# A change to a kernel

A Trainium2 kernel in raw Bass. Each change is traced through the code before it is run; then its result is given, and at the end why.

## The inputs

From the reference program:

~~~python
kernel_name = 'mk_flamingo_gated_d1_seqx_r4_073d47'
~~~

The reference program's inputs, by name, type and shape:

~~~text
x: float32 [32, 128, 256]
ctx_1024: float32 [32, 128, 256]
g_xattn: float32 [1]
g_ffn: float32 [1]
L0_xattn_igate_w: float32 [8, 768]
L0_xattn_igate_b: float32 [8]
L0_xattn_fgate_w: float32 [8, 768]
L0_xattn_fgate_b: float32 [8]
L0_xattn_ln_scale: float32 [256]
L0_ffn_wg: float32 [256, 8]
L0_ffn_w1: float32 [8, 256, 1024]
L0_ffn_b1: float32 [8, 1024]
L0_ffn_w2: float32 [8, 1024, 256]
L0_ffn_b2: float32 [8, 256]
~~~

## The kernel

This version passes the check below. Parts that the changes do not touch are left out, as marked.

~~~python
from contextlib import ExitStack
import concourse.bass as bass
from concourse import mybir
F32 = mybir.dt.float32
F32R = mybir.dt.float32r
BF16 = mybir.dt.bfloat16
I32 = mybir.dt.int32
U32 = mybir.dt.uint32
ALU = mybir.AluOpType
ACT = mybir.ActivationFunctionType
AX_X = mybir.AxisListType.X
P = 128
# ... lines 13 to 17 left out
def flamingo_block(nc, x, ctx_in, g_xattn, g_ffn, igate_w, igate_b, fgate_w, fgate_b, ln_scale,
                   wg, w1, b1, w2, b2, out):
    B, S, D = x.shape
    HEADS = igate_w.shape[0]
    DH = D // HEADS
    DC = D // P
    E, _, HID = w1.shape
    HC = HID // P
    TOP = 2
    N = B * S
    CAP = -(-TOP * N // E)
    assert out.shape[0] == N + CAP
    assert S == P and HEADS * DH == D and CAP % P == 0 and B % 16 == 0
    GB = 4
    GROUPS = B // GB
    GW = GB * S
# ... lines 34 to 37 left out
    VW = DH + 1
    VWIN = 3 * VW
    LPAD = 96
    SLOT_TILES = CAP // P
    W = E * SLOT_TILES
# ... lines 43 to 47 left out
    a_dram = nc.dram_tensor("a_scratch", [B, HEADS, PARTS, S], BF16, kind="Internal").ap()
    m_dram = nc.dram_tensor("m_scratch", [PARTS, B, HEADS, S], BF16, kind="Internal").ap()
    xn_dram = nc.dram_tensor("xn_scratch", [N, D + E], F32, kind="Internal").ap()
    x_rows = x.rearrange("b s d -> (b s) d")
    ctx_rows = ctx_in.rearrange("b s d -> (b s) d")
    with ExitStack() as keep:
        def sb(name, shape, dt=F32, stack=keep):
            return stack.enter_context(nc.sbuf_tensor(name, shape, dt))
        def sem(name):
            return keep.enter_context(nc.semaphore(name))
        ident = sb("ident", [P, P])
# ... lines 59 to 62 left out
        w_raw2 = sb("w_raw2", [P, HC, D])
        b1_rows = sb("b1_rows", [E * HC, P])
        b1_cols = sb("b1_cols", [P, E * HC])
        b2_all = sb("b2_all", [P, E, D])
        gx = sb("gx", [P, 2])
        tanh_g = sb("tanh_g", [P, 2])
        logits = sb("logits", [P, B, E])
# ... lines 70 to 82 left out
        qT = sb("qT", [P, DC, N], stack=att)
        kT = sb("kT", [P, DC, N], stack=att)
        cell = ExitStack()
        q_rows = sb("q_rows", [P, 2, GB, D], stack=cell)
# ... lines 87 to 90 left out
        gate_rows = sb("gate_rows", [2 * HEADS, 3 * D], stack=cell)
# ... lines 92 to 96 left out
        PW = PAIR_TILES * S
        ig_p = sb("ig_p", [P, PAIR_TILES, S], stack=cell)
        fg_p = sb("fg_p", [P, PAIR_TILES, S], stack=cell)
        fa = sb("fa", [P, PW], stack=cell)
        fe = sb("fe", [P, PW], stack=cell)
        fl = sb("fl", [P, PW], stack=cell)
        logf = sb("logf", [P, PW], stack=cell)
        cs = sb("cs", [P, PW], stack=cell)
        av = sb("av", [P, PW], stack=cell)
        mv = sb("mv", [P, PW], stack=cell)
        msum = sb("msum", [P, PW], stack=cell)
        nm = sb("nm", [P, PW], stack=cell)
        res1 = sb("res1", [P, 2, PW], stack=cell)
        negm = sb("negm", [P, PW], stack=cell)
        parts = sb("parts", [P, 2, PARTS, PW], BF16, stack=cell)
        ones_row = sb("ones_row", [P, S], stack=cell)
        zero_row = sb("zero_row", [P, S], stack=cell)
        nmT = sb("nmT", [P, B * HEADS], stack=cell)
        mask_bf = sb("mask_bf", [P, 4, S], BF16, stack=cell)
# ... lines 116 to 122 stand in the diff
        den = sb("den", [P, 2, HEADS], stack=cell)
        den2 = sb("den2", [P, 2, HEADS], stack=cell)
        rden = sb("rden", [P, 2, HEADS], stack=cell)
        hn = sb("hn", [P, 2, HEADS, DH], stack=cell)
        h_st = sb("h_st", [P, 2, 6], stack=cell)
        h_mv = sb("h_mv", [P, 2, 2], stack=cell)
        h_var = sb("h_var", [P, 1], stack=cell)
        h_rstd = sb("h_rstd", [P, 2, 1], stack=cell)
        h_sc = sb("h_sc", [P, 2, D], stack=cell)
        ls = sb("ls", [P, D], stack=cell)
        ls_t = sb("ls_t", [P, D], stack=cell)
        x_st = sb("x_st", [P, 6], stack=cell)
        x_mv = sb("x_mv", [P, 2, 2], stack=cell)
        x_var = sb("x_var", [P, 1], stack=cell)
        x_rstd = sb("x_rstd", [P, 2, 1], stack=cell)
        x_bias = sb("x_bias", [P, 2, 1], stack=cell)
        xnT = sb("xnT", [P, DC, S], stack=cell)
        wg_sb = sb("wg_sb", [P, DC, E], stack=cell)
        wg_pad = sb("wg_pad", [P, DC, LPAD // E, E], stack=cell)
        gates_only = ExitStack()
        x_in = sb("x_in", [P, 2, GB, D], stack=gates_only)
        c_in = sb("c_in", [P, 2, GB, D], stack=gates_only)
        gates_only.close()
        x_c = sb("x_c", [P, 4, D], stack=cell)
        c_c = sb("c_c", [P, 4, D], stack=cell)
        x1 = sb("x1", [P, 4, D], stack=cell)
        xn = sb("xn", [P, 4, D], stack=cell)
# ... lines 150 to 173 left out
        before = rt("before", [P, TOP, E, B])
        after = rt("after", [P, E, B])
# ... lines 176 to 196 left out
        w2h = sb("w2h", [P, 2, HC, D], F32R)
        w2l = sb("w2l", [P, 2, HC, D], F32R)
        xg = sb("xg", [P, 2, UT, D + E])
# ... lines 200 to 207 left out
        y_b = sb("y_b", [P, 2, UT, D])
        y_w = sb("y_w", [P, 2, UT, D])
        ps = keep.enter_context(nc.psum_tensor("ps", [P, 8, 512], F32))
# ... lines 211 to 230 left out
        gate_done = sem("gate_done")
# ... lines 232 to 239 left out
        const_v = sem("const_v")
        pe_ld = [sem("pe_ld0"), sem("pe_ld1")]
# ... lines 242 to 246 left out
        exp_done = sem("exp_done")
# ... lines 248 to 262 left out
        xnT_done = sem("xnT_done")
        lg_ps = sem("lg_ps")
        lg_done = sem("lg_done")
        x1_st = [sem("x1_st0"), sem("x1_st1")]
        xn_st = [sem("xn_st0"), sem("xn_st1")]
        dump_st = sem("dump_st")
# ... lines 269 to 292 left out
        ix_done = sem("ix_done")
        xg_ld = [sem("xg_ld0"), sem("xg_ld1")]
        xT_ps = sem("xT_ps")
        xh_done = sem("xh_done")
        xl_done = sem("xl_done")
        g1_ps = sem("g1_ps")
        gelu_done = sem("gelu_done")
        hh_done = sem("hh_done")
        hl_done = sem("hl_done")
        y_ps = sem("y_ps")
        yb_done = sem("yb_done")
        yw_done = sem("yw_done")
        six_done = sem("six_done")
        y_st = sem("y_st")
        MISC = 6
# ... lines 308 to 314 stand in the diff
        def last_use(m):
            return 3 if m >= 3 else m + HC - max(n for n in range(HC) if n % 3 == m)
        def live(step, n):
            return not isinstance(step, int) or 0 <= step < n
        block = keep.enter_context(nc.Block())
        @block.sync
        def _(sp):
            def load_group(g, k):
                if not isinstance(g, int) or g >= 2:
                    sp.wait_ge(kT_ps, 2 * (g - 1))
                    sp.sem_inc(waited, 1)
                sp.dma_start(c_in[:, k], ctx_rows[bass.ds(g * GW, GW)].rearrange("(b p) d -> p b d", p=P)).then_inc(c_ld[k], 16)
                if not isinstance(g, int) or g >= 2:
                    sp.wait_ge(q_done, 4 * (g - 1))
                    sp.sem_inc(waited, 1)
                sp.dma_start(x_in[:, k], x_rows[bass.ds(g * GW, GW)].rearrange("(b p) d -> p b d", p=P)).then_inc(x_ld[k], 16)
            load_group(0, 0)
            sp.dma_start(gate_rows[0:HEADS, :], igate_w).then_inc(gw_ld, 16)
            sp.dma_start(gate_rows[HEADS:2 * HEADS, :], fgate_w).then_inc(gw_ld, 16)
            sp.dma_start(b1_rows[:], b1.rearrange("e (m p) -> (e m) p", p=P)).then_inc(gw_ld, 16)
            load_group(1, 1)
            sp.dma_start(gate_b[0:HEADS, :], igate_b.rearrange("(h a) -> h a", a=1)).then_inc(misc_ld, 16)
            sp.dma_start(gate_b[HEADS:2 * HEADS, :], fgate_b.rearrange("(h a) -> h a", a=1)).then_inc(misc_ld, 16)
            sp.dma_start(ls[:], ln_scale.rearrange("(a d) -> a d", a=1).broadcast_to([P, D])).then_inc(misc_ld, 16)
            sp.dma_start(gx[:, 0:1], g_xattn.rearrange("(a d) -> a d", a=1).broadcast_to([P, 1])).then_inc(misc_ld, 16)
            sp.dma_start(gx[:, 1:2], g_ffn.rearrange("(a d) -> a d", a=1).broadcast_to([P, 1])).then_inc(misc_ld, 16)
            sp.dma_start(wg_sb[:], wg.rearrange("(c p) e -> p c e", p=P)).then_inc(misc_ld, 16)
            load_group(2, 0)
            load_group(3, 1)
            for g in range(4, GROUPS):
                load_group(g, g % 2)
# ... lines 346 to 352 stand in the diff
                    sp.wait_ge(gate_st[k], 16 * (t + 1) * GROUPS // (2 * PAIR_TILES))
                sp.dma_start(fg_p[:, t], pairs[t * BT:(t + 1) * BT, HEADS:2 * HEADS]).then_inc(pair_ld[t], 16)
                sp.dma_start(ig_p[:, t], pairs[t * BT:(t + 1) * BT, 0:HEADS]).then_inc(pair_ld[t], 16)
            def store_parts(t):
                ts = slice(t * S, (t + 1) * S)
                sp.wait_ge(sc_v[t], A_SPLIT)
                sp.dma_start(a_dram[t * BT:(t + 1) * BT].rearrange("b h j s -> (b h) j s"), parts[:, 0, :, ts]).then_inc(part_st[t], 16)
                sp.wait_ge(sc_v[t], M_SPLIT)
                sp.dma_start(m_dram[:, t * BT:(t + 1) * BT].rearrange("j b h s -> (b h) j s"), parts[:, 1, :, ts]).then_inc(part_st[t], 16)
            def load_qk(i, r):
                pair, t = 2 * i + r, r % 2
                if later(pair, 2):
# ... lines 365 to 373 stand in the diff
                sp.dma_start(z_lhs[PARTS:PARTS + KA, slots],
                             a_dram[bass.ds(2 * pair, 2)].rearrange("b h j s -> (h j) b s")).then_inc(pe_ld[t], 16)
                sp.dma_start(z_rhs[0:PARTS, slots],
                             m_dram[:, bass.ds(2 * pair, 2)].rearrange("j b h s -> j b (h s)")).then_inc(pe_ld[t], 16)
            def pair_rows(rows, pair):
                return rows[bass.ds(2 * pair * S, 2 * S)].rearrange("(b p) d -> p b d", p=P)
            def load_c(i, r):
                pair, t = 2 * i + r, r % 2
                if later(pair, 2):
                    sp.wait_ge(v_ready, 2 * pair - 2)
                sp.dma_start(c_c[:, 2 * t:2 * t + 2], pair_rows(ctx_rows, pair)).then_inc(cc_ld[t], 16)
            def load_x(i, r):
                pair, t = 2 * i + r, r % 2
                if later(pair, 2):
                    sp.wait_ge(x1_done, 2 * pair - 2)
                sp.dma_start(x_c[:, 2 * t:2 * t + 2], pair_rows(x_rows, pair)).then_inc(xc_ld[t], 16)
            def store_rows(i, r):
# ... lines 391 to 394 left out
                sp.dma_start(pair_rows(xn_dram, pair)[:, :, 0:D], xn[:, 2 * t:2 * t + 2]).then_inc(xn_st[t], 16)
            load_gates(0)
            sp.wait_ge(dump_st, 16)
# ... lines 398 to 403 left out
            sp.wait_ge(q_done, GB * GROUPS)
            sp.wait_ge(kT_ps, DC * GROUPS)
# ... lines 406 to 411 left out
            sp.wait_ge(qT_done, GROUPS)
            sp.wait_ge(kT_done, DC * GROUPS)
# ... lines 414 to 419 left out
            sp.dma_start(b2_all[:], b2.rearrange("(a e) d -> a e d", a=1).broadcast_to([P, E, D])).then_inc(w_ld, 16)
# ... lines 421 to 432 left out
            sp.dma_start(xn_dram[:, D:D + E].rearrange("(b p) e -> p b e", p=P), gw_all[:]).then_inc(gw_st, 16)
            with sp.Fori(1, E) as e:
# ... lines 435 to 437 left out
                sp.dma_start(w_raw1[:], w1[bass.ds(e, 1)].rearrange("e (c p) h -> p (e c) h", p=P)).then_inc(w_ld, 16)
                sp.wait_ge(w2h_done, e)
                sp.wait_ge(w2l_done, e)
                sp.dma_start(w_raw2[:], w2[bass.ds(e, 1)].rearrange("e (k p) d -> p (e k) d", p=P)).then_inc(w_ld, 16)
            sp.wait_ge(y_st, 16 * E * SLOT_TILES)
        @block.gpsimd
        def _(pool):
            nc.gpsimd.memset(ident[:], 0.0).then_inc(rt_c, 1)
            nc.gpsimd.memset(later_bf[:], 0.0).then_inc(rt_c, 1)
            pool.wait_ge(rt_c, 2)
            nc.gpsimd.affine_select(out=ident[:], in_=ident[:], compare_op=ALU.not_equal, fill=1.0, base=0,
# ... lines 449 to 466 left out
            nc.gpsimd.tensor_copy(ident_bf[:], ident[:]).then_inc(const_ready, 1)
# ... lines 468 to 471 left out
            nc.gpsimd.affine_select(out=mask_bf[:], in_=mask_bf[:], compare_op=ALU.is_ge, fill=MASKED, base=0,
                                    pattern=[[0, 4], [1, S]], channel_multiplier=-1).then_inc(const_ready, 1)
            nc.gpsimd.memset(z_lhs[0:PARTS], 1.0).then_inc(const_ready, 1)
            for g in range(2, 4):
                group_rstd(g, g % 2)
                for j in range(PARTS):
                    if (j < 2) == (g == 2):
                        pool.wait_ge(rt_c, 5 + j)
                        nc.gpsimd.affine_select(out=z_rhs[:, 0].rearrange("p (h s) -> p h s", h=HEADS),
                                                in_=z_rhs[:, 0].rearrange("p (h s) -> p h s", h=HEADS),
                                                compare_op=ALU.not_equal, fill=1.0, base=-(PARTS + j),
                                                pattern=[[-PARTS, HEADS], [0, S]], channel_multiplier=1).then_inc(rt_c, 1)
            with pool.Fori(2, GROUPS // 2) as i:
# ... lines 485 to 490 left out
            for e in range(E):
                nc.gpsimd.memset(rank[:, :, e:e + 1], float(E - e)).then_inc(rt_p, 1)
# ... lines 493 to 499 left out
            def head_rstd(i, r):
                b, k = 4 * i + r, r % 2
                if later(b, 1):
                    pool.wait_ge(h_rs, b)
                if later(b, 2):
# ... lines 505 to 510 left out
            def row_rstd(i, r):
                b, k = 4 * i + r, r % 2
                if later(b, 1):
                    pool.wait_ge(x_rs, b)
                if later(b, 2):
# ... lines 516 to 523 left out
                nc.gpsimd.tensor_scalar(x_bias[:, k], x_mv[:, k, 0:1], x_rstd[:, k], -1.0, ALU.mult, ALU.mult).then_inc(x_rs, 1)
# ... lines 525 to 536 left out
            pool.wait_ge(lg_done, B)
# ... lines 538 to 541 left out
            for q in range(4):
                if q == 2:
                    pool.wait_ge(gw_v, 7)
                    nc.gpsimd.tensor_tensor(gval[:], probs[:], grec[:].unsqueeze(1).broadcast_to([P, TOP, B]), ALU.mult).then_inc(gw_p, 1)
                    pool.wait_ge(gw_p, 1)
                    nc.gpsimd.tensor_scalar(gw_t[:], gval[:], tanh_g[:, 1:2], None, ALU.mult).then_inc(gw_p, 1)
                    pool.wait_ge(gw_p, 2)
                    nc.gpsimd.tensor_tensor(gw_e[:].rearrange("p k b e -> p (k b) e"), chosen[:].rearrange("p k b e -> p (k b) e"),
                                            gw_t[:].rearrange("p k b -> p (k b)").unsqueeze(2).broadcast_to([P, KT, E]),
                                            ALU.mult).then_inc(gw_p, 1)
# ... lines 552 to 554 left out
                ks = slice(q * QK, (q + 1) * QK)
                nc.gpsimd.tensor_tensor(colval[:, ks, 0], colhot[:, ks], tile1[:, ks].unsqueeze(2).broadcast_to([P, QK, W]),
                                        ALU.mult).then_inc(cv_id, 1)
# ... lines 558 to 561 left out
            pool.wait_ge(dump_st, 16)
            def gather(u, k):
# ... lines 564 to 568 left out
                nc.gpsimd.tensor_copy(g_ix[:, k], gather_idx[:, bass.ds(u * UT, UT)]).then_inc(ix_done, 1)
                pool.wait_ge(ix_done, u + 1)
                pool.sem_inc(waited, 1)
                for j in range(UT):
                    nc.gpsimd.indirect_dma_start(xg[:, k, j], None, xn_dram,
                                                 bass.IndirectOffsetOnAxis(ap=g_ix[:, k, j:j + 1], axis=0)).then_inc(xg_ld[k], 16)
            def scatter(u, k):
# ... lines 576 to 578 left out
                nc.gpsimd.tensor_copy(s_ix[:, k], scatter_idx[:, bass.ds(u * UT, UT)]).then_inc(six_done, 1)
                pool.wait_ge(six_done, u + 1)
                for j in range(UT):
                    pool.wait_ge(yw_done, UT * u + j + 1)
                    pool.sem_inc(waited, 1)
                    nc.gpsimd.indirect_dma_start(out, bass.IndirectOffsetOnAxis(ap=s_ix[:, k, j:j + 1], axis=0),
# ... lines 585 to 599 left out
        def _(act):
            def copy_kT(g):
                for c in range(DC):
                    act.wait_ge(kT_ps, DC * g + c + 1)
                    nc.scalar.copy(kT[:, c, bass.ds(g * GW, GW)], ps[:, c, :]).then_inc(kT_done, 1)
            def copy_gates(g, k):
# ... lines 606 to 608 left out
                nc.scalar.activation(gates_sb[:, k], ps[0:2 * HEADS, 4, :], ACT.Identity, bias=gate_b[:, 0:1]).then_inc(gate_done, 1)
                act.wait_ge(gate_done, g + 1)
                act.dma_start(gates_dram[:, bass.ds(g * GW, GW)], gates_sb[:, k]).then_inc(gate_st[k], 16)
            def softplus(t):
                ts = slice(t * S, (t + 1) * S)
                act.wait_ge(sc_v[t], 1)
                nc.scalar.activation(fe[:, ts], fa[:, ts], ACT.Exp).then_inc(sc_a[t], 1)
                act.wait_ge(sc_a[t], 1)
                nc.scalar.activation(fl[:, ts], fe[:, ts], ACT.Ln, bias=1.0).then_inc(sc_a[t], 1)
            def exp_max(t):
                ts = slice(t * S, (t + 1) * S)
                act.wait_ge(sc_v[t], 7)
                nc.scalar.activation(nm[:, ts], msum[:, ts], ACT.Exp, scale=-1.0).then_inc(sc_a[t], 1)
            for g in range(GROUPS):
                copy_kT(g)
                if g == 0:
                    act.wait_ge(wT_done, 1)
                    nc.scalar.copy(gate_wT[:], ps[:, 5, 0:3 * DC * 2 * HEADS].rearrange("p (c g) -> p c g", g=2 * HEADS)).then_inc(wT_copied, 1)
                    nc.scalar.copy(b1_cols[:], ps[:, 6, 0:E * HC]).then_inc(wT_copied, 1)
                    act.wait_ge(misc_ld, 16 * MISC)
                    nc.scalar.activation(tanh_g[:], gx[:], ACT.Tanh).then_inc(tg_done, 1)
                if g == GROUPS - 1:
                    softplus(0)
                if g >= 2:
                    copy_gates(g - 2, g % 2)
                if g == 4:
                    act.wait_ge(rt_c, 8)
                    for k in range(1, 4):
                        nc.scalar.copy(z_rhs[:, k], z_rhs[:, 0]).then_inc(const_ready, 1)
            copy_gates(GROUPS - 2, 0)
            exp_max(0)
            copy_gates(GROUPS - 1, 1)
            def decays(i, r):
                b, k = 4 * i + r, r % 2
                if later(b, 2):
                    act.wait_ge(cT_done, b - 1)
                act.wait_ge(z_ps, b + 1)
                nc.scalar.activation(decay[:, k], ps[:, 0:2, :].rearrange("p a b -> p (a b)"), ACT.Exp).then_inc(exp_done, 1)
            def values(i, r):
                b, k = 4 * i + r, r % 2
                if later(b, 2):
                    act.wait_ge(h_ps, b - 1)
                act.wait_ge(cc_ld[r // 2 % 2], 16 * (i + r // 4) + 16)
                nc.scalar.copy(v_ext[:, k, 0:HEADS * VW].rearrange("p (h e) -> p h e", e=VW)[:, :, 0:DH],
                                      c_c[:, r % 4].rearrange("p (h e) -> p h e", e=DH)).then_inc(v_ready, 1)
            def norm_rows(i, r):
                b, k, t = 4 * i + r, r % 2, r % 4
                if later(b, 4):
                    act.wait_ge(xnT_ps, b - 3)
                    act.wait_ge(xn_st[t // 2], 16 * (i + r // 4))
                act.wait_ge(x_rs, b + 1)
                nc.scalar.activation(xn[:, t], x1[:, t], ACT.Identity, bias=x_bias[:, k, 0:1],
                                     scale=x_rstd[:, k, 0:1]).then_inc(xn_done, 1)
            def copy_xnT(i, r):
                b = 4 * i + r
                if later(b, 1):
                    act.wait_ge(lg_ps, b)
                act.wait_ge(xnT_ps, b + 1)
                nc.scalar.copy(xnT[:], ps[:, 6, 0:DC * S].rearrange("p (c s) -> p c s", s=S)).then_inc(xnT_done, 1)
            def copy_logits(i, r):
                b = 4 * i + r
                act.wait_ge(lg_ps, b + 1)
                nc.scalar.copy(logits[:, bass.ds(b, 1)].rearrange("p a e -> p (a e)"), ps[:, 7, 0:E]).then_inc(lg_done, 1)
            def act_step(i, r):
                for stage, lag in ((copy_xnT, 5), (decays, 0), (copy_logits, 5), (norm_rows, 4), (values, 0)):
                    if live(4 * i + r - lag, B):
                        stage(i, r - lag)
            for r in range(8):
                act_step(0, r)
                if r == 2:
                    softplus(1)
                if r == 3:
                    exp_max(1)
            with act.Fori(2, B // 4) as i:
                for r in range(4):
                    act_step(i, r)
            for r in range(B, B + LAST_LAG):
                act_step(0, r)
            act.wait_ge(top_v, 2)
            nc.scalar.activation(rexp[:], rz[:], ACT.Exp).then_inc(rt_a, 1)
            for q in range(4):
                ks = slice(q * QK, (q + 1) * QK)
                act.wait_ge(pos_v[q // 2], 5 + q // 2)
                nc.scalar.copy(row_rep[:, q], row_i[:, ks].unsqueeze(2).broadcast_to([P, QK, P])).then_inc(row_done, 1)
                act.wait_ge(hot_v, q + 1)
                nc.scalar.mul(colval[:, ks, 1], colhot[:, ks], part_f[:, 0:1]).then_inc(cv_w, 1)
            def split_w(i, r):
                e, k = 2 * i + r // 2, r // 2 % 2
                act.wait_ge(w_ld, 32 * e + 48)
                if later(e, 2):
                    act.wait_ge(g1_ps, 2 * HC * (e - 1))
                nc.scalar.copy(w1h[:, k], w_raw1[:]).then_inc(w1h_done, 1)
                if later(e, 2):
                    act.wait_ge(y_ps, 2 * 2 * (e - 1))
                nc.scalar.copy(w2h[:, k], w_raw2[:]).then_inc(w2h_done, 1)
            def keep_weights(i, r):
                u, k = 4 * i + r, r % 2
                act.wait_ge(xg_ld[k], 16 * UT * (2 * i + r // 2 + 1))
                if later(u, 4):
                    act.wait_ge(yw_done, UT * (u - 3))
                nc.scalar.copy(w_u[:, r % 4].unsqueeze(2), xg[:, k, :, bass.ds(D + 2 * i + r // 2, 1)]).then_inc(wu_done, 1)
            def round_x(i, r):
                u, k = 4 * i + r, r % 2
                for c in range(DC):
                    act.wait_ge(xT_ps, DC * u + c + 1)
                    if later(u, 2):
                        act.wait_ge(g1_ps, HC * (u - 1))
                    nc.scalar.copy(xh[:, k, c], ps[:, c, :]).then_inc(xh_done, 1)
            def gelu(i, r):
                u = 4 * i + r
                for m in range(HC):
                    act.wait_ge(g1_ps, HC * u + m + 1)
                    if later(u, 1) or m >= 3:
                        act.wait_ge(hl_done, HC * u + m + 1 - last_use(m))
                    act.sem_inc(waited, 1)
                    nc.scalar.activation(hf[:, m % 3], ps[:, 2 + m % 3, :], ACT.Gelu,
                                         bias=b1_cols[:, bass.ds(HC * (2 * i + r // 2) + m, 1)]).then_inc(gelu_done, 1)
            def weigh_y(i, r):
                u, k = 4 * i + r, r % 2
                for j in range(UT):
                    if j % 2 == 0:
                        act.wait_ge(yb_done, 2 * u + j // 2 + 1)
                    if later(u, 2):
                        act.wait_ge(y_st, 16 * UT * (u - 1))
                    nc.scalar.mul(y_w[:, k, j], y_b[:, k, j], w_u[:, r % 4, j:j + 1]).then_inc(yw_done, 1)
            def act_unit(i, r):
                for stage, lag in ((gelu, 1), (keep_weights, 0), (round_x, 0), (split_w, 0), (weigh_y, 2)):
                    if live(4 * i + r - lag, UNITS) and (stage is not split_w or later(4 * i + r, 1) and r % 2 == 0):
# ... lines 737 to 749 left out
        def _(pe):
            def keep_clock(n, bank=7):
                for _ in range(n):
                    nc.tensor.matmul(ps[:, bank, 0:P], ident[:], ident[:], start=True, stop=True)
            pe.wait_ge(const_ready, 1)
            keep_clock(6)
            def turn_ctx(g, k):
                pe.wait_ge(c_ld[k], 16 * ((g - k) // 2) + 16 if isinstance(g, int) else 8 * (g - k) + 16)
                for c in range(DC):
                    if not isinstance(g, int) or g >= 1:
                        pe.wait_ge(kT_done, DC * (g - 1) + c + 1)
                    for b in range(GB):
                        last = nc.tensor.transpose(ps[:, c, b * S:(b + 1) * S], c_in[:, k, b, c * P:(c + 1) * P], ident[:])
                    last.then_inc(kT_ps, 1)
            def turn_q(g, k):
# ... lines 765 to 767 left out
                for c in range(DC):
                    for b in range(GB):
                        last = nc.tensor.transpose(ps[:, 2 + c, b * S:(b + 1) * S], q_rows[:, k, b, c * P:(c + 1) * P], ident[:])
                last.then_inc(qT_ps, 1)
            def gates(g):
                pe.wait_ge(qT_done, g + 1)
                pe.wait_ge(kT_done, DC * (g + 1))
                if not isinstance(g, int) or g >= 1:
                    pe.wait_ge(gate_done, g)
                for c in range(DC):
                    nc.tensor.matmul(ps[0:2 * HEADS, 4, :], gate_wT[:, c], qT[:, c, bass.ds(g * GW, GW)], start=(c == 0), stop=False)
                for c in range(DC):
                    last = nc.tensor.matmul(ps[0:2 * HEADS, 4, :], gate_wk[:, c], kT[:, c, bass.ds(g * GW, GW)], start=False, stop=(c == DC - 1))
                last.then_inc(gate_ps, 1)
            for g in range(GROUPS):
# ... lines 783 to 787 left out
                if g == 0:
                    pe.wait_ge(gw_ld, 16 * 3)
                    for c in range(3 * DC):
                        nc.tensor.transpose(ps[:, 5, c * 2 * HEADS:(c + 1) * 2 * HEADS], gate_rows[:, c * P:(c + 1) * P],
                                            ident[0:2 * HEADS, 0:2 * HEADS])
                    nc.tensor.transpose(ps[:, 6, 0:E * HC], b1_rows[:], ident[0:E * HC, 0:E * HC]).then_inc(wT_done, 1)
# ... lines 794 to 800 left out
            gates(GROUPS - 2)
            turn_q(GROUPS - 1, (GROUPS - 1) % 2)
            gates(GROUPS - 1)
            def turn_max(t):
                pe.wait_ge(sc_a[t], 3)
                nc.tensor.transpose(ps[:, 7, t * P:(t + 1) * P], nm[:, t * S:(t + 1) * S], ident[:]).then_inc(nmT_ps, 1)
            def exponents(i, r):
                b, t = 4 * i + r, r % 4
                pe.wait_ge(pe_ld[t // 2], LOADS * (i + r // 4) + LOADS)
                if later(b, 1):
                    pe.wait_ge(exp_done, b)
                for n in range(2):
                    nc.tensor.matmul(ps[:, n, :], z_lhs[:, t], z_rhs[:, t, n * 512:(n + 1) * 512], start=True, stop=False)
                    last = nc.tensor.matmul(ps[:, n, :], ident_bf[:], mask_bf[:].rearrange("p j s -> p (j s)"), start=False, stop=True)
                last.then_inc(z_ps, 1)
            def scores(i, r):
                b, t = 4 * i + r, r % 4
# ... lines 818 to 825 stand in the diff
                pe.wait_ge(cT_done, b + 1)
                pe.wait_ge(v_ready, b + 1)
                if later(b, 1):
                    pe.wait_ge(hn_done, b)
                for h in range(HEADS):
                    last = nc.tensor.matmul(ps[:, 4 + h // 4, (h % 4) * P:(h % 4) * P + VWIN], cT[:, k, h * S:(h + 1) * S],
                                            v_ext[:, k, h * VW:h * VW + VWIN], start=True, stop=True)
                last.then_inc(h_ps, 1)
            def turn_xn(i, r):
                b = 4 * i + r
                if later(b, 1):
                    pe.wait_ge(xnT_done, b)
                pe.wait_ge(xn_done, b + 1)
                for c in range(DC):
                    last = nc.tensor.transpose(ps[:, 6, c * S:(c + 1) * S], xn[:, r % 4, c * P:(c + 1) * P], ident[:])
                last.then_inc(xnT_ps, 1)
            def router(i, r):
                b = 4 * i + r
                if later(b, 1):
                    pe.wait_ge(lg_done, b)
                pe.wait_ge(xnT_done, b + 1)
                for c in range(DC):
                    last = nc.tensor.matmul(ps[:, 7, 0:LPAD], xnT[:, c], wg_pad[:, c].rearrange("p r e -> p (r e)"),
                                            start=(c == 0), stop=(c == DC - 1))
                last.then_inc(lg_ps, 1)
            def pe_step(i, r):
                for stage, lag in ((turn_xn, 5), (exponents, 0), (scores, 0), (router, 5), (head_sums, 1)):
                    if live(4 * i + r - lag, B):
                        stage(i, r - lag)
            pe.wait_ge(const_ready, CONSTS)
            pe.wait_ge(const_v, 4)
            for r in range(8):
                if r == 1:
                    turn_max(0)
                if r == 5:
                    turn_max(1)
                    pe.wait_ge(nmT_done, 2)
                pe_step(0, r)
            with pe.Fori(2, B // 4) as i:
                for r in range(4):
                    pe_step(i, r)
            for r in range(B, B + LAST_LAG):
                pe_step(0, r)
            for k in range(TOP):
                pe.wait_ge(oh_done, k + 1)
                oh = onehot[:, k].rearrange("p e b -> p (e b)")
                nc.tensor.matmul(ps[:, 2 * k, 0:E * B], ones_bf[:], oh, start=True, stop=True)
                nc.tensor.matmul(ps[:, 2 * k + 1, 0:E * B], later_bf[:], oh, start=True, stop=True).then_inc(count_ps, 1)
            pe.wait_ge(lg_done, B)
            for q in range(4):
# ... lines 876 to 880 left out
                for kt in range(q * QK, (q + 1) * QK):
                    last = nc.tensor.matmul(ps[:, 4, 0:2 * W], rowhot[:, kt], colval[:, kt].rearrange("p a w -> p (a w)"),
                                            start=(kt == 0), stop=(kt == KT - 1))
            last.then_inc(slot_ps, 1)
            def turn_x(i, r):
                u, k = 4 * i + r, r % 2
                pe.wait_ge(xg_ld[k], 16 * UT * (2 * i + r // 2 + 1))
                for c in range(DC):
                    if later(u, 1):
                        pe.wait_ge(xl_done, DC * (u - 1) + c + 1)
                    for j in range(UT):
                        last = nc.tensor.transpose(ps[:, c, j * P:(j + 1) * P], xg[:, k, j, c * P:(c + 1) * P], ident[:])
                    last.then_inc(xT_ps, 1)
            def hidden(i, r):
# ... lines 895 to 897 left out
                for m in range(HC):
                    bank = 2 + m % 3
                    if later(u, 1) or m >= 3:
                        pe.wait_ge(gelu_done, HC * u + m + 1 - last_use(m))
                    ms = slice(m * P, (m + 1) * P)
                    for c in range(DC):
# ... lines 904 to 907 left out
                        last = nc.tensor.matmul(ps[:, bank, :], w1l[:, wk, c, ms], xh[:, k, c], start=False, stop=(c == DC - 1))
                    last.then_inc(g1_ps, 1)
            def outputs(i, r):
# ... lines 911 to 914 left out
                for j in range(UT):
                    if j % 2 == 0 and later(u, 1):
                        pe.wait_ge(yb_done, 2 * (u - 1) + j // 2 + 1)
                    js = slice(j * P, (j + 1) * P)
                    o = ps[:, 5 + j // 2, (j % 2) * D:(j % 2 + 1) * D]
                    for m in range(HC):
                        nc.tensor.matmul(o, hh[:, k, m, js], w2h[:, wk, m], start=(m == 0), stop=False)
                        nc.tensor.matmul(o, hh[:, k, m, js], w2l[:, wk, m], start=False, stop=False)
                        last = nc.tensor.matmul(o, hl[:, k, m, js], w2h[:, wk, m], start=False, stop=(m == HC - 1))
                    if j % 2 == 1:
                        last.then_inc(y_ps, 1)
            def pe_unit(i, r):
                for stage, lag in ((hidden, 1), (turn_x, 0), (outputs, 2)):
                    if live(4 * i + r - lag, UNITS):
                        stage(i, r - lag)
            pe.wait_ge(slots_done, 2)
            keep_clock(14)
            for r in range(4):
                pe_unit(0, r)
            with pe.Fori(1, UNITS // 4) as i:
                for r in range(4):
                    pe_unit(i, r)
            for r in range(UNITS, UNITS + 2):
# ... lines 938 to 944 stand in the diff
                    dve.wait_ge(stats_done, g)
                if not isinstance(g, int) or g >= 2:
                    dve.wait_ge(q_done, GB * (g - 1))
                    dve.wait_ge(rstd_done, g - 1)
                for b in range(GB):
                    last = nc.vector.bn_stats(g_stats[:, b], x_in[:, k, b])
                last.then_inc(g_seq, 1)
                dve.wait_ge(g_seq, g + 1)
                dve.sem_inc(waited, 1)
                for b in range(GB):
                    last = nc.vector.bn_aggr(g_mv[:, k, b], g_stats[:, b])
                last.then_inc(stats_done, 1)
            def normalise(g, k):
                dve.wait_ge(rstd_done, g + 1)
# ... lines 959 to 961 left out
                for b in range(GB):
                    nc.vector.tensor_scalar(q_rows[:, k, b], x_in[:, k, b], g_mv[:, k, b, 0:1], g_rstd[:, k, b:b + 1],
                                            ALU.subtract, ALU.mult).then_inc(q_done, 1)
            def copy_qT(g):
                dve.wait_ge(qT_ps, g + 1)
                nc.vector.tensor_copy(qT[:, :, bass.ds(g * GW, GW)], ps[:, 2:4, :]).then_inc(qT_done, 1)
            def fgate_abs(t):
                dve.wait_ge(pair_ld[t], 16 * 2)
                nc.vector.scalar_tensor_tensor(out=fa[:, t * S:(t + 1) * S], in0=fg_p[:, t], scalar=-1.0, in1=fg_p[:, t], op0=ALU.mult,
                                               op1=ALU.min).then_inc(sc_v[t], 1)
            def scans(t):
                ts = slice(t * S, (t + 1) * S)
# ... lines 974 to 977 left out
                nc.vector.tensor_tensor_scan(cs[:, ts], ones_row[:], logf[:, ts], 0.0, ALU.mult, ALU.add).then_inc(sc_v[t], 1)
# ... lines 979 to 983 left out
                nc.vector.tensor_scalar(negm[:, ts], mv[:, ts], -1.0, None, ALU.mult).then_inc(sc_v[t], 1)
                nc.vector.tensor_tensor(msum[:, ts], cs[:, ts], mv[:, ts], ALU.add).then_inc(sc_v[t], 1)
            def split_scans(t):
                ts = slice(t * S, (t + 1) * S)
# ... lines 988 to 996 left out
                for n in range(2):
                    dve.wait_ge(sc_v[t], 12 + n)
                    nc.vector.tensor_tensor(parts[:, n, 2, ts], res1[:, n, ts], parts[:, n, 1, ts], ALU.subtract).then_inc(sc_v[t], 1)
            def keep_max(t):
                dve.wait_ge(nmT_ps, t + 1)
                nc.vector.tensor_scalar(nmT[:, t * P:(t + 1) * P], ps[:, 7, t * P:(t + 1) * P], NORM_EPS, None, ALU.add).then_inc(nmT_done, 1)
            stats(0, 0)
            dve.wait_ge(wT_copied, 1)
            nc.vector.tensor_tensor(gate_wk[:], gate_wT[:, DC:2 * DC], gate_wT[:, 2 * DC:3 * DC], ALU.add).then_inc(wk_ready, 1)
            for g in range(1, GROUPS):
                if g >= 2:
                    copy_qT(g - 2)
                normalise(g - 1, (g - 1) % 2)
                if g == GROUPS - 1:
# ... lines 1011 to 1017 stand in the diff
                    nc.vector.memset(zero_row[:], 0.0)
                    dve.wait_ge(misc_ld, 16 * MISC)
                    nc.vector.tensor_copy(wg_pad[:], wg_sb[:].unsqueeze(2).broadcast_to([P, DC, LPAD // E, E])).then_inc(const_v, 1)
                    dve.wait_ge(tg_done, 1)
                    nc.vector.tensor_scalar(ls_t[:], ls[:], tanh_g[:, 0:1], None, ALU.mult).then_inc(const_v, 1)
            copy_qT(GROUPS - 2)
            scans(0)
            normalise(GROUPS - 1, (GROUPS - 1) % 2)
            split_scans(0)
            copy_qT(GROUPS - 1)
            def weigh(i, r):
                b, k = 4 * i + r, r % 2
                if later(b, 2):
                    dve.wait_ge(h_ps, b - 1)
                dve.wait_ge(exp_done, b + 1)
                dve.wait_ge(s_ps, b + 1)
                nc.vector.scalar_tensor_tensor(out=cT[:, k], in0=ps[:, 2:4, :].rearrange("p a b -> p (a b)"),
                                               scalar=float(DH) ** -0.5, in1=decay[:, k], op0=ALU.mult,
                                               op1=ALU.mult).then_inc(cT_done, 1)
            hp = ps[:, 4:6, :].rearrange("p a (h w) -> p (a h) w", w=P)
            hrow = hn[:].rearrange("p k h e -> p k (h e)")
            def head_den(i, r):
                b, k = 4 * i + r, r % 2
                if later(b, 2):
                    dve.wait_ge(hsc_done, b - 1)
                dve.wait_ge(h_ps, b + 1)
                nc.vector.scalar_tensor_tensor(out=den[:, k].unsqueeze(2), in0=hp[:, :, DH:DH + 1], scalar=NORM_EPS,
                                               in1=nmT[:, bass.ds(b * HEADS, HEADS)].unsqueeze(2),
                                               op0=ALU.subtract, op1=ALU.max, reverse0=True).then_inc(p1_seq, 1)
            def head_den2(i, r):
                k = r % 2
                dve.wait_ge(p1_seq, 4 * (4 * i + r) + 1)
                nc.vector.scalar_tensor_tensor(out=den2[:, k].unsqueeze(2), in0=hp[:, :, DH:DH + 1], scalar=NORM_EPS,
                                               in1=den[:, k].unsqueeze(2), op0=ALU.add, op1=ALU.max).then_inc(p1_seq, 1)
            def head_rden(i, r):
                k = r % 2
                dve.wait_ge(p1_seq, 4 * (4 * i + r) + 2)
                nc.vector.reciprocal(rden[:, k], den2[:, k]).then_inc(p1_seq, 1)
            def head_scale(i, r):
                k = r % 2
                dve.wait_ge(p1_seq, 4 * (4 * i + r) + 3)
                nc.vector.tensor_tensor(hn[:, k], hp[:, :, 0:DH], rden[:, k].unsqueeze(2).broadcast_to([P, HEADS, DH]),
                                        ALU.mult).then_inc(hn_done, 1)
# ... lines 1061 to 1063 left out
            def head_mean(i, r):
                b, k = 4 * i + r, r % 2
                if later(b, 2):
# ... lines 1067 to 1070 left out
            def head_center(i, r):
                b, k = 4 * i + r, r % 2
                if later(b, 2):
                    dve.wait_ge(x1_done, b - 1)
                dve.wait_ge(h_stat, b + 1)
                nc.vector.scalar_tensor_tensor(out=h_sc[:, k], in0=hrow[:, k], scalar=h_mv[:, k, 0:1], in1=ls_t[:],
                                               op0=ALU.subtract, op1=ALU.mult).then_inc(hsc_done, 1)
            def residual(i, r):
# ... lines 1079 to 1081 left out
                if later(b, 4):
# ... lines 1083 to 1085 left out
                nc.vector.scalar_tensor_tensor(out=x1[:, t], in0=h_sc[:, k], scalar=h_rstd[:, k], in1=x_c[:, t],
                                               op0=ALU.mult, op1=ALU.add).then_inc(x1_done, 1)
            def row_stats(i, r):
                b = 4 * i + r
                if later(b, 1):
# ... lines 1091 to 1093 left out
            def row_mean(i, r):
                b, k = 4 * i + r, r % 2
                if later(b, 2):
# ... lines 1097 to 1106 left out
            dve.wait_ge(const_v, 4)
# ... lines 1108 to 1130 left out
            dve.wait_ge(lg_done, B)
            nc.vector.tensor_reduce(rmax[:], logits[:], AX_X, ALU.max).then_inc(top_v, 1)
            dve.wait_ge(top_v, 1)
            nc.vector.tensor_tensor(rz[:], logits[:], over(rmax[:]), ALU.subtract).then_inc(top_v, 1)
            def first_key():
                dve.wait_ge(top_v, 2)
                nc.vector.scalar_tensor_tensor(out=rkey[:, 0], in0=rz[:], scalar=0.0, in1=rank[:], op0=ALU.is_ge,
                                               op1=ALU.mult).then_inc(top_v, 1)
# ... lines 1139 to 1147 left out
            def drop_first():
                dve.wait_ge(rt_a, 1)
                nc.vector.scalar_tensor_tensor(out=score[:], in0=chosen[:, 0], scalar=-2.0, in1=rexp[:],
                                               op0=ALU.mult, op1=ALU.add).then_inc(top_v, 1)
# ... lines 1152 to 1157 left out
            def second_key():
                dve.wait_ge(top_v, 8)
                nc.vector.tensor_tensor(rkey[:, 1], req[:], rank[:], ALU.mult).then_inc(top_v, 1)
            def pos_before(k):
                dve.wait_ge(count_ps, k + 1)
                nc.vector.tensor_tensor_scan(before[:, k].rearrange("p e b -> p (e b)"), reset[:].rearrange("p e b -> p (e b)"),
                                             ps[:, 2 * k, 0:E * B], 0.0, ALU.mult, ALU.add).then_inc(pos_v[k], 1)
# ... lines 1165 to 1178 left out
            def pos_own(k):
                dve.wait_ge(pos_v[k], 2 + k)
                nc.vector.tensor_tensor(locsel[:, k], loc[:, k], onehot[:, k], ALU.mult).then_inc(pos_v[k], 1)
# ... lines 1182 to 1186 left out
            def pos_cut(k):
                kb = slice(k * B, (k + 1) * B)
# ... lines 1189 to 1192 left out
                nc.vector.tensor_scalar(col_b[:, kb], kmax[:, k], -float(SLOT_TILES), float(W), ALU.mult, ALU.add).then_inc(pos_v[k], 1)
            def pos_column(k):
                kb = slice(k * B, (k + 1) * B)
                dve.wait_ge(pos_v[k], 6 + k)
                nc.vector.tensor_tensor(col_s[:, kb], col_i[:, kb], col_b[:, kb], ALU.add).then_inc(pos_v[k], 1)
            def hot_columns(q):
                ks = slice(q * QK, (q + 1) * QK)
# ... lines 1200 to 1214 left out
            def soft_best():
                dve.wait_ge(gw_v, 3)
                nc.vector.tensor_tensor(probs[:], best[:], rrec[:].unsqueeze(1).broadcast_to([P, TOP, B]), ALU.mult).then_inc(gw_v, 1)
# ... lines 1218 to 1267 left out
            nc.vector.scalar_tensor_tensor(out=slot_t[:], in0=slot_n[:, 0], scalar=float(S), in1=slot_n[:, 1], op0=ALU.mult,
# ... lines 1269 to 1271 left out
            nc.vector.tensor_scalar(gather_idx[:], slot_t[:], -float(P), 0.0, ALU.add, ALU.max).then_inc(slots_done, 1)
            dve.wait_ge(rt_v, 3)
            nc.vector.tensor_tensor(dumped[:], empty[:], dump[:], ALU.mult).then_inc(rt_v, 1)
            dve.wait_ge(rt_v, 4)
            nc.vector.scalar_tensor_tensor(out=scatter_idx[:], in0=slot_t[:], scalar=-float(P), in1=dumped[:],
# ... lines 1277 to 1288 left out
            def split_h(i, r):
                u, k = 4 * i + r, r % 2
                if later(u, 2):
# ... lines 1292 to 1297 left out
            def bias_y(i, r):
                u, k = 4 * i + r, r % 2
                for j in range(UT // 2):
                    dve.wait_ge(y_ps, 2 * u + j + 1)
                    if later(u, 2):
                        dve.wait_ge(yw_done, UT * (u - 1))
                    nc.vector.tensor_tensor(y_b[:, k, 2 * j:2 * j + 2], ps[:, 5 + j, :].rearrange("p (a d) -> p a d", d=D),
                                            b2_all[:, bass.ds(2 * i + r // 2, 1)].broadcast_to([P, 2, D]), ALU.add).then_inc(yb_done, 1)
            def dve_unit(i, r):
                for stage, lag in ((split_h, 1), (rest_x, 0), (rest_w, 0), (bias_y, 2)):
                    if live(4 * i + r - lag, UNITS) and (stage is not rest_w or later(4 * i + r, 1) and r % 2 == 0):
# ... lines 1309 to 1340 left out
~~~

## The check

Each version is built for the chip and then run in the instruction-level simulator with its race detector on. The run must end, and the outputs must be finite and agree with the reference within bounds. A version can fail by a data race, a semaphore race, a deadlock, NaN or inf, wrong values, a read of memory that it has not written, or a refusal by the build. The simulator fills memory that was never written with NaN and refuses most reads of bytes that still belong to an earlier tile.

## Change 1, to the kernel above

~~~diff
--- before.py
+++ after.py
@@ -116,7 +116,8 @@
         z_lhs = sb("z_lhs", [P, 4, S], BF16, stack=cell)
         z_rhs = sb("z_rhs", [P, 4, HEADS * S], BF16, stack=cell)
         k_st = sb("k_st", [P, 2, DC, 2, S], stack=cell)
-        q_bd = sb("q_bd", [P, 2, DC, 4, 2, S], stack=cell)
+        q_st = sb("q_st", [P, 2, DC, 2, S], stack=cell)
+        zero_rows = sb("zero_rows", [P, CAP * D // P], stack=cell)
         v_ext = sb("v_ext", [P, 2, (HEADS + 2) * VW], stack=cell)
         decay = sb("decay", [P, 2, HEADS * S], stack=cell)
         cT = sb("cT", [P, 2, HEADS * S], stack=cell)
@@ -308,7 +309,7 @@
         A_SPLIT, M_SPLIT = 14, 15
         CONSTS = 10
         NJ = 4
-        LOADS = 16 * (NJ + 3)
+        LOADS = 16 * 4
         LAST_LAG = 5
         def later(step, n):
             return not isinstance(step, int) or step >= n
@@ -346,7 +347,7 @@
                 if g == 5:
                     sp.wait_ge(const_v, 2)
                     sp.dma_start(out[N:N + CAP].rearrange("(p j) d -> p (j d)", p=P),
-                                 q_bd[:, 1].rearrange("p c j b s -> p (c j b s)")).then_inc(dump_st, 16)
+                                 zero_rows[:]).then_inc(dump_st, 16)
             pairs = gates_dram.rearrange("h (b s) -> b h s", s=S)
             def load_gates(t):
                 for k in range(2):
@@ -365,9 +366,7 @@
                     sp.wait_ge(s_ps, 2 * pair - 2)
                 two = bass.ds(2 * pair * S, 2 * S)
                 sp.dma_start(k_st[:, t], kT[:, :, two].rearrange("p c (b s) -> p c b s", s=S)).then_inc(pe_ld[t], 16)
-                for j in range(NJ):
-                    sp.dma_start(q_bd[j * DH:(j + 1) * DH, t, :, j],
-                                 qT[j * DH:(j + 1) * DH, :, two].rearrange("p c (b s) -> p c b s", s=S)).then_inc(pe_ld[t], 16)
+                sp.dma_start(q_st[:, t], qT[:, :, two].rearrange("p c (b s) -> p c b s", s=S)).then_inc(pe_ld[t], 16)
             def load_z(i, r):
                 pair, t = 2 * i + r, r % 2
                 slots = slice(2 * t, 2 * t + 2)
@@ -818,8 +817,10 @@
                 if later(b, 1):
                     pe.wait_ge(cT_done, b)
                 for c in range(DC):
-                    last = nc.tensor.matmul(ps[:, 2 + c, :].rearrange("p (j s) -> p j s", s=S), k_st[:, t // 2, c, t % 2],
-                                            q_bd[:, t // 2, c, :, t % 2], start=True, stop=True)
+                    for j in range(NJ):
+                        js = slice(j * DH, (j + 1) * DH)
+                        last = nc.tensor.matmul(ps[:, 2 + c, j * S:(j + 1) * S], k_st[js, t // 2, c, t % 2],
+                                                q_st[js, t // 2, c, t % 2], start=True, stop=True)
                 last.then_inc(s_ps, 1)
             def head_sums(i, r):
                 b, k = 4 * i + r, r % 2
@@ -938,7 +939,7 @@
                 pe_unit(0, r)
         @block.vector
         def _(dve):
-            nc.vector.memset(q_bd[:, 0], 0.0).then_inc(const_v, 1)
+            nc.vector.memset(zero_rows[:, 0:CAP * D // P // 2], 0.0).then_inc(const_v, 1)
             def stats(g, k):
                 dve.wait_ge(x_ld[k], 16 * ((g - k) // 2) + 16 if isinstance(g, int) else 8 * (g - k) + 16)
                 if not isinstance(g, int) or g >= 1:
@@ -1011,7 +1012,7 @@
                     fgate_abs(0)
                 stats(g, g % 2)
                 if g == 3:
-                    nc.vector.memset(q_bd[:, 1], 0.0).then_inc(const_v, 1)
+                    nc.vector.memset(zero_rows[:, CAP * D // P // 2:], 0.0).then_inc(const_v, 1)
                 if g == 4:
                     nc.vector.memset(ones_bf[:], 1.0)
                     nc.vector.memset(ones_row[:], 1.0)
~~~

### Trace

1. The diff, hunk by hunk.
 - Allocation: `q_bd` goes; `q_st` `[P, 2, DC, 2, S]` and `zero_rows` `[P, CAP * D // P]` arrive, both in `cell`.
 - `LOADS` changes from `16 * (NJ + 3)` to `16 * 4`; it is the threshold on `pe_ld`.
 - The dump DMA to `out[N:N + CAP]` now reads `zero_rows[:]`, with `dump_st` as before.
 - `load_qk` replaces four quarter-partition loads by one 128-partition load of `q_st[:, t]`, on `pe_ld[t]`.
 - `scores` replaces one 512-column matmul per `c` by four 128-column matmuls on partition slices `js`, into banks 2 and 3.
 - Two DVE memsets move from halves of `q_bd` to halves of `zero_rows`, with `const_v`.

2. Dimensions. `ps[:, 2 + c, :]` viewed as `(j s)` with `S` = 128 gives four heads per bank. `copy_qT` copies banks `2:4` into all `DC` chunks, so `DC` = 2 and D = 256. With `NJ` = 4 slices covering 128 partitions, `DH` = 32 and `HEADS` = 8. The old `q_bd[:, 1]` held 2·4·2·128 = 2048 elements per partition, which had to equal `CAP * D // P`, so `CAP` = 1024.
 Per partition, `q_bd` took 16 KiB. `q_st` takes 2·2·2·128·4 = 4 KiB and `zero_rows` takes 8 KiB. The total in `cell` falls by 4 KiB, so space is not a concern. Aliasing with the routing buffers depends on lines left out and cannot be judged.

3. Are all bytes of `zero_rows` written before the dump? The first memset covers columns 0 to 1023 and the second, at `g == 3`, columns 1024 to 2047. Each gives `const_v` one increment, and both run on DVE. The SP queue has `sp.wait_ge(const_v, 2)` directly before the DMA. The later increments, for `wg_pad` and `ls_t`, follow the second memset in DVE order and bring the total to 4, as `pe.wait_ge(const_v, 4)` expects. The count of 2 means both memsets finished. The destination view `p (j d)` also has 2048 columns. This closes.

4. Does the new `LOADS` match the DMAs? For one pair and slot `t`, `pe_ld[t]` receives `k_st`, `q_st`, the `z_lhs` load and the `z_rhs` load: four times 16, or 64. The old count was `k_st`, four `q_bd` loads and two z loads: seven, so 112. For b = 0 (i = 0, r = 0) the wait is 64; for b = 4 it is 64·(0 + 1) + 64 = 128, the second pair on slot 0. For b = 2, slot 1 waits 64. In the `Fori` at i = 2, r = 0, b = 8 waits 192, which is pair 4, the third on slot 0. Full counts are required each time. The last block in the main sequence, i = 7, r = 3, waits 64·8 = 512 on slot 1, and its eight pairs supply 512. The arithmetic is exact.

5. Can a DMA overwrite `q_st` while `scores` reads it? Pair 2 uses slot 0 again and waits `s_ps >= 2 * 2 - 2` = 2, so the scores of b = 0 and b = 1 must be finished. Pair 4 waits for 6, covering b = 4 and 5. `last.then_inc(s_ps, 1)` sits on the fourth matmul of c = 1. The Trainium skill, on TensorE, says that matmuls start and end in program order even when packed, so that increment covers all eight reads. The waits for pairs 0 and 1 are unnecessary, since nothing read `q_st` earlier. The whole destination is loaded, with no dependence on zeros.

6. Are the new matmul operands the same mathematics? For c = 0, j = 1, `js` = 32:64, so the contraction uses partitions 32 to 63 of both `k_st[js, ...]` and `q_st[js, ...]`. The output is 128 partitions by columns 128 to 255 of bank 2. The old block diagonal had zeros outside those rows, so each head's score is the same. Starts of 0, 32, 64 and 96 are legal row positions, and lhsT and rhs begin at the same partition. `start=True` on each clears bits in the bank but not data; the other three column ranges survive because nothing is accumulated on them later. Values taken one matmul at a time are right.

7. What happens when those matmuls run together? For b = 0, c = 0, PE issues four in a row:
 - j = 0: rows 0–31, bank 2, columns 0–127.
 - j = 1: rows 32–63, bank 2, columns 128–255.
 - j = 2: rows 64–95, bank 2, columns 256–383.
 - j = 3: rows 96–127, bank 2, columns 384–511.
 Each uses a different row group and all 128 output partitions. No wait stands between them: the only waits, such as `cT_done`, precede the `c` loop. The same happens in bank 3 for c = 1, and again for all 32 values of b.

8. Does queue order or disjoint columns protect them? The Trainium skill's tensor-engine page describes matmuls in distinct row groups as concurrent, with starts about 4 ns apart. Ordered ends do not separate writes in flight. Its PSUM page says different row tiles may not write one PSUM bank at the same time, that software must synchronise them, and that a collision was measured in one bank and quadrant at four or more fp32 columns per matmul. Here each writes 128 fp32 columns over all four quadrants, so disjoint columns give no safety. The old matmul spanned all 128 rows, so consecutive ones were not different row tiles; the zero blocks kept this hazard out.

9. Is there another conflict with bank readers? `weigh` reads banks 2 and 3 after `s_ps >= b + 1`, and the next `scores` waits `cT_done >= b`. Those cross-engine uses are ordered. `exponents` uses banks 0 and 1, and `head_sums` banks 4 and 5. Only the four writers inside a bank lack an order.

10. Weighing. Fill, counts, reload waits and arithmetic hold, and nothing points to deadlock or uninitialised reads. The earliest fault is at b = 0, j = 1, where a second row tile writes bank 2 beside j = 0 with nothing between them. It recurs in every block. The forecast is a data race in the form of a PSUM bank conflict; the remaining doubt is whether the simulator treats same-queue row tiles as concurrent, since otherwise the values come out right.

Verdict before the run: it fails with a data race (chance of passing: 32 in 100).

### Result

The version failed with a data race.

~~~text
PsumBankConflict: PSUM bank conflict (core 0): PE WRITE(ps) and the earlier PE WRITE(ps) both use PSUM bank 2, partitions 0-31, and nothing orders them: the earlier instruction is PE instruction #183 and engine PE is only synchronized with PE instructions through #174. PSUM collision: two Tensor Engine matmuls from different row tiles (stationary operands at SBUF partitions 0 and 32, tiling mode 32x128) write the same PSUM bank quadrant (partitions 0-127 and 0-127) without ordering. The PE array runs different row tiles of one tiling mode concurrently; on trn2 this is NRT error 1004 (PSUM_COLLISION) at 4 or more fp32 columns per matmul and silently wrong sums at 1-2 columns.
Prior Instruction I-2392 :  PE Matmult out=[dt.float32@ps_set+1024:[[4096, 128], [1, 128]]] in=[dt.float32@q_st_set:[[1024, 32], [1, 128]], dt.float32@k_st_set:[[1024, 32], [1, 128]]] start_tensor_calc=True stop_tensor_calc=True tile_size=(32, 128) tile_position=(0, 0) 
Current Instruction I-2393 :  PE Matmult out=[dt.float32@ps_set+1152:[[4096, 128], [1, 128]]] in=[dt.float32@q_st_set+32768:[[1024, 32], [1, 128]], dt.float32@k_st_set+32768:[[1024, 32], [1, 128]]] start_tensor_calc=True stop_tensor_calc=True tile_size=(32, 128) tile_position=(32, 0) 
  F
~~~

## Trying a fix

Steps 7 and 8 found this fault. Instructions I-2392 and I-2393 are j = 0 and j = 1 of c = 0: stationary partitions 0 and 32, mode 32x128, both in bank 2. A repair must complete each row tile before the next enters its bank; too few banks are free to separate four tiles.

~~~diff
--- before.py
+++ after.py
@@ -262,4 +262,5 @@
         xn_done = sem("xn_done")
         xnT_ps = sem("xnT_ps")
+        qk_row = sem("qk_row")
         xnT_done = sem("xnT_done")
         lg_ps = sem("lg_ps")
@@ -817,9 +818,13 @@
                 if later(b, 1):
                     pe.wait_ge(cT_done, b)
-                for c in range(DC):
-                    for j in range(NJ):
-                        js = slice(j * DH, (j + 1) * DH)
+                for j in range(NJ):
+                    js = slice(j * DH, (j + 1) * DH)
+                    if j > 0:
+                        pe.wait_ge(qk_row, (NJ - 1) * b + j)
+                    for c in range(DC):
                         last = nc.tensor.matmul(ps[:, 2 + c, j * S:(j + 1) * S], k_st[js, t // 2, c, t % 2],
                                                 q_st[js, t // 2, c, t % 2], start=True, stop=True)
+                    if j < NJ - 1:
+                        last.then_inc(qk_row, 1)
                 last.then_inc(s_ps, 1)
             def head_sums(i, r):
~~~

With j outermost, consecutive matmuls of one row tile fill banks 2 and 3, and the wait on `qk_row` puts their completion before the next tile. Each block adds three increments, so the thresholds are 3b + 1 to 3b + 3; `cT_done` orders successive blocks. The fourth tile alone raises `s_ps`, so its count stays. One semaphore is added. The remaining risk is a fault in the shifted SBUF layout, whose overlaps are partly left out; a pass is likely. Chance of passing: 80 in 100.

The patched version passed the check.

The run confirms that the repaired order passes with values in bounds; it was not run on a chip. The patch cures the fault, giving up overlap between row tiles. The try's "must" and "too few banks are free" hold only as allotted: `head_sums` needs 7·33 + 99 = 330 columns, and `turn_xn` and `router` 256 + 96, each fitting one bank. Repacking those stages would free two banks, so that with banks 2 and 3 each of the four row tiles could have its own.

## Why change 1 failed

The deciding rule is on the Trainium skill's PSUM page and in the message: different row tiles of one tiling mode run together and may not write one bank and quadrant at once.

The fault is not only the simulator's: the page measured error 1004 on trn2. This version was not run there.

The trace in hindsight. Steps 7 and 8 decided it, and they hold.

Step 7's "all 32 values of b" was given without derivation, but holds: `CAP` = 1024 makes B = 4E, `ps[:, 2 * k, 0:E * B]` must fit 512 columns, the assertion requires `B % 16 == 0`, and the dump at `g == 5` needs at least six groups, so E = 8 and B = 32. Step 4's last wait of 512 follows; its matching of loads to slots rests on call lines left out.

The result settles step 10's doubt: the simulator does treat same-queue row tiles as concurrent. The patched version keeps the 32-partition slices and passes once a semaphore wait orders the row tiles.

To carry over. When matmuls use different row tiles of one tiling mode, as after a full-height matmul is split over partition slices, check that no two of them write the same PSUM bank and quadrant unless the later one waits for the earlier one's completion; separate columns and queue order do not protect them.
